# A change to a kernel

A Trainium2 kernel in Tile. Each change is traced through the code before it is run; then its result is given, and at the end why.

## The reference

~~~python
import numpy as np
import jax
import jax.numpy as jnp
def _softmax(x, axis=-1):
    return jax.nn.softmax(x, axis=axis)
def _gelu(x):
    return jax.nn.gelu(x, approximate=True)
def _silu(x):
    return jax.nn.silu(x)
def _sigmoid(x):
    return jax.nn.sigmoid(x)
def _layernorm(x, axis=-1, eps=1e-5):
    m = jnp.mean(x, axis=axis, keepdims=True)
    v = jnp.var(x, axis=axis, keepdims=True)
    return (x - m) / jnp.sqrt(v + eps)
def _scatter_add(tgt, idx, src, axis=0):
    return tgt.at[idx].add(src)
def _segment_sum(src, seg, n):
    return jax.ops.segment_sum(src, seg, n)
kernel_name = 'mk_rec_standalone_d1_rec_730d6a'
def setup_inputs(seed: int = 0):
    np.random.seed(seed)
    _w = jnp.asarray
    def _rec_inputs():
        import jax
        import jax.numpy as jnp
        _rk = jax.random.key(seed)
        r_x = 7.22013e-05 + 1.00017 * jax.random.normal(jax.random.fold_in(_rk, 1), (4096, 32, 64), jnp.float32)
        return r_x
    r_x = _rec_inputs()
    def _L0_rec_setup():
        import jax, jax.numpy as jnp
        import numpy as np
        NUM_FIELDS = 32
        EMBED_DIM = 64
        BATCH = 4096
        key = jax.random.key(seed)
        kx, kw = jax.random.split(key)
        x = jax.random.normal(kx, (BATCH, NUM_FIELDS, EMBED_DIM), dtype=jnp.float32)
        std = float(np.sqrt(2.0 / (EMBED_DIM + EMBED_DIM)))
        W = jax.random.normal(kw, (EMBED_DIM, EMBED_DIM), dtype=jnp.float32) * std
        return {'x': x, 'W': W}
    _L0_rec_all = _L0_rec_setup()
    _L0_rec_in = {k: v for k, v in _L0_rec_all.items() if k in ('W', )}
    del _L0_rec_all
    return {
        "r_x": r_x,
        "L0_rec_W": _L0_rec_in["W"],
    }
def reference(r_x, L0_rec_W):
    import jax
    import jax.numpy as jnp
    def _L0_rec_ref(x, W):
        import jax, jax.numpy as jnp
        import numpy as np
        NUM_FIELDS = 32
        EMBED_DIM = 64
        BATCH = 4096
        vid = jnp.einsum('bfd,de->bfe', x, W)
        F_ = x.shape[1]
        idx_i, idx_j = jnp.triu_indices(F_, k=1)
        return x[:, idx_i, :] * vid[:, idx_j, :]
    y = _L0_rec_ref(r_x, L0_rec_W)
    return y
~~~

## The kernel

This version passes the check below.

~~~python
from contextlib import ExitStack
import concourse.bass as bass
import concourse.tile as tile
from concourse import mybir
from concourse.masks import make_identity
from concourse._compat import with_exitstack
F32 = mybir.dt.float32
ALU = mybir.AluOpType
def field_chunks(nf, most):
    chunks, cur, size = [], [], 0
    for i in range(nf - 1):
        n = nf - 1 - i
        if cur and size + n > most:
            chunks.append((cur, size))
            cur, size = [], 0
        cur.append(i)
        size += n
    chunks.append((cur, size))
    return chunks
@with_exitstack
def pairwise_bilinear_kernel(
    ctx: ExitStack,
    tc: tile.TileContext,
    x: bass.AP,
    w: bass.AP,
    out: bass.AP,
):
    nc = tc.nc
    P = 128
    B, F, D = x.shape
    NT = B // P
    TPB = 4
    GRP = 8
    NGRP = F // (2 * GRP)
    CHUNK = 66
    AHEAD = 2
    const = ctx.enter_context(tc.tile_pool(name="const", bufs=1))
    xpool = ctx.enter_context(tc.tile_pool(name="x", bufs=AHEAD + 1))
    tpool = ctx.enter_context(tc.tile_pool(name="xT", bufs=2))
    vpool = ctx.enter_context(tc.tile_pool(name="vid", bufs=2))
    opool = ctx.enter_context(tc.tile_pool(name="out", bufs=6))
    ps_t = ctx.enter_context(
        tc.tile_pool(name="ps_t", bufs=3, space=bass.MemoryType.PSUM)
    )
    ps_v = ctx.enter_context(
        tc.tile_pool(name="ps_v", bufs=2, space=bass.MemoryType.PSUM)
    )
    def load(t):
        xt = xpool.tile([P, F, D], F32, tag="x", name=f"x_{t}")
        nc.sync.dma_start(out=xt, in_=x[t * P : (t + 1) * P])
        return xt
    loaded = [load(t) for t in range(min(AHEAD, NT))]
    w2 = const.tile([P, D], F32)
    nc.scalar.dma_start(out=w2[0:D, :], in_=w)
    nc.scalar.dma_start(out=w2[D : 2 * D, :], in_=w)
    ident = const.tile([P, P], F32)
    make_identity(nc, ident)
    chunks = field_chunks(F, CHUNK)
    for t in range(NT):
        if t + AHEAD < NT:
            loaded.append(load(t + AHEAD))
        xt = loaded[t]
        xT = tpool.tile([P, F // 2, P], F32, tag="xT", name=f"xT_{t}")
        for g in range(F // 2 // TPB):
            pt = ps_t.tile([P, TPB, P], F32, tag="pt", name=f"pt_{t}_{g}")
            for k in range(TPB):
                f = 2 * (g * TPB + k)
                nc.tensor.transpose(pt[:, k, :], xt[:, f : f + 2, :], ident)
            nc.scalar.copy(xT[:, g * TPB : (g + 1) * TPB, :], pt)
        vid = vpool.tile([P, F // 2, 2, D], F32, tag="vid", name=f"vid_{t}")
        for g in range(NGRP):
            pv = ps_v.tile([P, 2, GRP, D], F32, tag="pv", name=f"pv_{t}_{g}")
            for k in range(GRP):
                pair = g * GRP + k
                for h in range(2):
                    if pair == 0 and h == 0:
                        continue
                    nc.tensor.matmul(
                        pv[:, h, k, :],
                        lhsT=xT[h * D : (h + 1) * D, pair, :],
                        rhs=w2[h * D : (h + 1) * D, :],
                        start=True,
                        stop=True,
                    )
            for h in range(2):
                k0 = 1 if g == 0 and h == 0 else 0
                nc.scalar.copy(
                    vid[:, g * GRP + k0 : (g + 1) * GRP, h, :], pv[:, h, k0:, :]
                )
        vid = vid.rearrange("p g h e -> p (g h) e")
        start = 0
        for c, (fields, size) in enumerate(chunks):
            ot = opool.tile([P, CHUNK, D], F32, tag="o", name=f"o_{t}_{c}")
            at = 0
            for i in fields:
                n = F - 1 - i
                nc.vector.tensor_tensor(
                    ot[:, at : at + n, :],
                    xt[:, i : i + 1, :].to_broadcast([P, n, D]),
                    vid[:, i + 1 :, :],
                    ALU.mult,
                )
                at += n
            nc.sync.dma_start(
                out=out[t * P : (t + 1) * P, start : start + size, :],
                in_=ot[:, :size, :],
            )
            start += size
_INS = ["r_x", "L0_rec_W"]
_OUTS = [((4096, 496, 64), "float32")]
def kernel(**inputs):
    import numpy as _np
    import concourse.bacc as _bacc
    import concourse.tile as _tile
    from concourse import mybir as _mybir
    from concourse.bass_utils import run_bass_kernel_spmd as _run
    nc = _bacc.Bacc("TRN2", target_bir_lowering=False, num_devices=1)
    arrays, args = {}, []
    for name in _INS:
        a = _np.ascontiguousarray(inputs[name])
        arrays[f"in_{name}_dram"] = a
        args.append(nc.dram_tensor(f"in_{name}_dram", a.shape, _mybir.dt.from_np(a.dtype), kind="ExternalInput").ap())
    for i, (shape, dtype) in enumerate(_OUTS):
        dt = _mybir.dt.from_np(_np.dtype(dtype))
        args.append(nc.dram_tensor(f"out_{i}_dram", shape, dt, kind="ExternalOutput").ap())
    with _tile.TileContext(nc) as tc:
        pairwise_bilinear_kernel(tc, *args)
    r = _run(nc, [arrays], core_ids=[0])
    got = tuple(r.results[0][f"out_{i}_dram"] for i in range(len(_OUTS)))
    return got[0]
~~~

## The check

Each version is built for the chip and then run in the instruction-level simulator with its race detector on. The run must end, and the outputs must be finite and agree with the reference within bounds. A version can fail by a data race, a semaphore race, a deadlock, NaN or inf, wrong values, a read of memory that it has not written, or a refusal by the build. The simulator fills memory that was never written with NaN and refuses most reads of bytes that still belong to an earlier tile. Tile gives a tile its slot at its first write; tiles of one tag take their slots in the order in which the code first writes them, while other ready work may be reordered; a deadlock over slots is found when the kernel is built.

## Change 1, to the kernel above

~~~diff
--- before.py
+++ after.py
@@ -6,17 +6,9 @@
 from concourse._compat import with_exitstack
 F32 = mybir.dt.float32
 ALU = mybir.AluOpType
-def field_chunks(nf, most):
-    chunks, cur, size = [], [], 0
-    for i in range(nf - 1):
-        n = nf - 1 - i
-        if cur and size + n > most:
-            chunks.append((cur, size))
-            cur, size = [], 0
-        cur.append(i)
-        size += n
-    chunks.append((cur, size))
-    return chunks
+SLOTS = [(0, 6), (6, 13), (13, 31)]
+FIRST = [(13, 31, [24, 18, 13]), (6, 13, [10, 8, 6]), (0, 6, [4, 2, 0])]
+SECOND = [(0, 6, [2, 4, 6]), (6, 13, [8, 10, 13]), (13, 31, [18, 31])]
 @with_exitstack
 def pairwise_bilinear_kernel(
     ctx: ExitStack,
@@ -28,53 +20,58 @@
     nc = tc.nc
     P = 128
     B, F, D = x.shape
-    NT = B // P
+    NP = F * (F - 1) // 2
+    R = 2
+    G = B // (P * R)
     TPB = 4
-    GRP = 8
-    NGRP = F // (2 * GRP)
-    CHUNK = 66
-    AHEAD = 2
+    GRP = F // 2 // TPB
+    SLOT = 171
+    AHEAD = 3
+    xg = x.rearrange("(g p r) f d -> g p r f d", p=P, r=R)
+    og = out.rearrange("(g p r) n d -> g p r n d", p=P, r=R)
+    off = [i * (F - 1) - i * (i - 1) // 2 for i in range(F)]
     const = ctx.enter_context(tc.tile_pool(name="const", bufs=1))
-    xpool = ctx.enter_context(tc.tile_pool(name="x", bufs=AHEAD + 1))
-    tpool = ctx.enter_context(tc.tile_pool(name="xT", bufs=2))
+    xpool = ctx.enter_context(tc.tile_pool(name="x", bufs=AHEAD))
+    tpool = ctx.enter_context(tc.tile_pool(name="xT", bufs=1))
     vpool = ctx.enter_context(tc.tile_pool(name="vid", bufs=2))
-    opool = ctx.enter_context(tc.tile_pool(name="out", bufs=6))
+    opool = ctx.enter_context(tc.tile_pool(name="out", bufs=3))
     ps_t = ctx.enter_context(
-        tc.tile_pool(name="ps_t", bufs=3, space=bass.MemoryType.PSUM)
+        tc.tile_pool(name="ps_t", bufs=4, space=bass.MemoryType.PSUM)
     )
     ps_v = ctx.enter_context(
         tc.tile_pool(name="ps_v", bufs=2, space=bass.MemoryType.PSUM)
     )
-    def load(t):
-        xt = xpool.tile([P, F, D], F32, tag="x", name=f"x_{t}")
-        nc.sync.dma_start(out=xt, in_=x[t * P : (t + 1) * P])
-        return xt
-    loaded = [load(t) for t in range(min(AHEAD, NT))]
     w2 = const.tile([P, D], F32)
     nc.scalar.dma_start(out=w2[0:D, :], in_=w)
     nc.scalar.dma_start(out=w2[D : 2 * D, :], in_=w)
+    def load(g):
+        xt = xpool.tile([P, R, F, D], F32, tag="x", name=f"x_{g}")
+        if g == 0:
+            h = F // 2
+            nc.sync.dma_start(out=xt[:, 0, h:, :], in_=xg[g][:, 0, h:, :])
+            nc.sync.dma_start(out=xt[:, 0, :h, :], in_=xg[g][:, 0, :h, :])
+            for r in range(1, R):
+                nc.sync.dma_start(out=xt[:, r], in_=xg[g][:, r])
+        else:
+            nc.sync.dma_start(out=xt, in_=xg[g])
+        return xt
+    loaded = [load(g) for g in range(AHEAD)]
     ident = const.tile([P, P], F32)
     make_identity(nc, ident)
-    chunks = field_chunks(F, CHUNK)
-    for t in range(NT):
-        if t + AHEAD < NT:
-            loaded.append(load(t + AHEAD))
-        xt = loaded[t]
-        xT = tpool.tile([P, F // 2, P], F32, tag="xT", name=f"xT_{t}")
-        for g in range(F // 2 // TPB):
-            pt = ps_t.tile([P, TPB, P], F32, tag="pt", name=f"pt_{t}_{g}")
-            for k in range(TPB):
-                f = 2 * (g * TPB + k)
-                nc.tensor.transpose(pt[:, k, :], xt[:, f : f + 2, :], ident)
+    def project(xt, r, tag, order):
+        xT = tpool.tile([P, F // 2, P], F32, tag="xT", name=f"xT_{tag}")
+        vid = vpool.tile([P, F // 2, 2, D], F32, tag="vid", name=f"vid_{tag}")
+        for g in order:
+            pairs = range(g * TPB, (g + 1) * TPB)
+            pt = ps_t.tile([P, TPB, P], F32, tag="pt", name=f"pt_{tag}_{g}")
+            for k, pair in enumerate(pairs):
+                nc.tensor.transpose(
+                    pt[:, k, :], xt[:, r, 2 * pair : 2 * pair + 2, :], ident
+                )
             nc.scalar.copy(xT[:, g * TPB : (g + 1) * TPB, :], pt)
-        vid = vpool.tile([P, F // 2, 2, D], F32, tag="vid", name=f"vid_{t}")
-        for g in range(NGRP):
-            pv = ps_v.tile([P, 2, GRP, D], F32, tag="pv", name=f"pv_{t}_{g}")
-            for k in range(GRP):
-                pair = g * GRP + k
+            pv = ps_v.tile([P, 2, 2 * TPB, D], F32, tag="pv", name=f"pv_{tag}_{g}")
+            for k, pair in enumerate(pairs):
                 for h in range(2):
-                    if pair == 0 and h == 0:
-                        continue
                     nc.tensor.matmul(
                         pv[:, h, k, :],
                         lhsT=xT[h * D : (h + 1) * D, pair, :],
@@ -82,30 +79,45 @@
                         start=True,
                         stop=True,
                     )
-            for h in range(2):
-                k0 = 1 if g == 0 and h == 0 else 0
-                nc.scalar.copy(
-                    vid[:, g * GRP + k0 : (g + 1) * GRP, h, :], pv[:, h, k0:, :]
-                )
-        vid = vid.rearrange("p g h e -> p (g h) e")
-        start = 0
-        for c, (fields, size) in enumerate(chunks):
-            ot = opool.tile([P, CHUNK, D], F32, tag="o", name=f"o_{t}_{c}")
-            at = 0
-            for i in fields:
-                n = F - 1 - i
-                nc.vector.tensor_tensor(
-                    ot[:, at : at + n, :],
-                    xt[:, i : i + 1, :].to_broadcast([P, n, D]),
-                    vid[:, i + 1 :, :],
-                    ALU.mult,
-                )
-                at += n
-            nc.sync.dma_start(
-                out=out[t * P : (t + 1) * P, start : start + size, :],
-                in_=ot[:, :size, :],
+            nc.scalar.copy(
+                vid[:, g * TPB : (g + 1) * TPB].rearrange("p k h e -> p h k e"),
+                pv[:, :, :TPB, :],
             )
-            start += size
+        return vid.rearrange("p g h e -> p (g h) e")
+    def products(xt, vid, ot, base, r, fields):
+        for i in fields:
+            n = F - 1 - i
+            nc.vector.tensor_tensor(
+                ot[:, off[i] - base : off[i] - base + n, :],
+                xt[:, r, i : i + 1, :].to_broadcast([P, n, D]),
+                vid[:, i + 1 :, :],
+                ALU.mult,
+            )
+    for g in range(G):
+        xt = loaded[g]
+        for r in range(R):
+            t = g * R + r
+            first = t == 0
+            vid = project(xt, r, t, range(GRP - 1, -1, -1) if first else range(GRP))
+            plan = FIRST if first else SECOND if t == 1 else None
+            for s, (lo, hi) in enumerate(SLOTS):
+                if plan:
+                    lo, hi, ends = plan[s]
+                else:
+                    ends = [hi]
+                ot = opool.tile([P, SLOT, D], F32, tag="o", name=f"o_{t}_{s}")
+                base = off[lo]
+                at = hi if first else lo
+                for e in ends:
+                    a, b = (e, at) if first else (at, e)
+                    products(xt, vid, ot, base, r, range(b - 1, a - 1, -1) if first else range(a, b))
+                    nc.sync.dma_start(
+                        out=og[g][:, r, off[a] : off[b], :],
+                        in_=ot[:, off[a] - base : off[b] - base, :],
+                    )
+                    at = e
+        if g + AHEAD < G:
+            loaded.append(load(g + AHEAD))
 _INS = ["r_x", "L0_rec_W"]
 _OUTS = [((4096, 496, 64), "float32")]
 def kernel(**inputs):
~~~

### Trace

1. Hunks in order.
- Hunk 1: `field_chunks` is replaced by the tables `SLOTS`, `FIRST`, `SECOND` of field ranges.
- Hunk 2: batch is viewed as `(g p r)` with R=2, G=16; `off` is added; tag "x" becomes [128,2,32,64] with 3 bufs; "xT" 1 buf; "o" 3 bufs; "pt" 4 bufs; `load(0)` is split into three DMAs; `project` interleaves transposes and matmuls per group of 4 pairs; "pv" is [128,2,8,64]; the skip of pair 0, h 0 is removed.
- Hunk 3: the two `pv` copies become one rearranged copy; `products` is added; "o" tiles are [128,171,64]; stores go to `og[g][:, r, off[a]:off[b], :]`; the next load moves to the end of the g trip.

2. Does SBUF fit? Bytes per partition: x 2·32·64·4 = 16384 × 3 = 49152; xT 16·128·4 = 8192 × 1; vid 16·2·64·4 = 8192 × 2 = 16384; o 171·64·4 = 43776 × 3 = 131328; w2 256; ident 512. The sum is 49152 + 8192 + 16384 + 131328 + 768 = 205824 bytes, 201 KiB. The Trainium skill, "SBUF — State Buffer", gives 224 KiB active less 16 KiB of descriptor scratch, about 208 KiB or 212992 bytes. The margin is about 7,000 bytes. The body of `make_identity` is not printed, so any scratch of its own is not counted.

3. Does PSUM fit? `pt` is 4·128·4 = 2048 bytes, one bank, × 4 = 4 banks. `pv` is 2·8·64·4 = 4096 bytes, two banks, × 2 = 4 banks. That is 8 of 8 banks, full but not over.

4. Do the row tiles collide in a bank? `lhsT=xT[h * D : (h + 1) * D, pair, :]` starts at partition 0 or 64, so h=0 and h=1 are different row tiles. The Trainium skill, "PSUM — Partial Sum Buffer", says different row tiles may not write one bank at the same time. `pv[:, h, k, :]` lies at byte h·2048 + k·256 with k = 0..3: h=0 fills bytes 0..1023 of the first bank, h=1 bytes 2048..3071 in the second. The `2 * TPB` in the shape keeps the halves a bank apart. Transposes read all 128 partitions of `xt` and write `pt`, a different tile. Every matmul has `start=True, stop=True`, so nothing accumulates and cleared written-bits do no harm.

5. Does the new copy read unwritten PSUM? `pv[:, :, :TPB, :]` covers h 0..1, k 0..3, exactly the eight blocks written, now including pair 0, h 0. Blocks k 4..7 stay unread. The output view "p k h e -> p h k e" has shape [128,2,4,64], equal to the input; both sides have three free dims with partitions on dim 0. Element (h,k) lands at `vid[:, 4g+k, h]`, field 2(4g+k)+h after the `(g h)` merge. The transpose of `xt[:, r, 2*pair : 2*pair+2, :]` puts field 2·pair on partitions 0..63 and 2·pair+1 on 64..127, matching h. The read spans two banks in one ScalarE instruction; the Trainium skill, "Advanced Engine Details and Errata", states that trn2 allows that.

6. Coverage of `xT` and `vid`. GRP = 32//2//4 = 4. For t=0 the order is 3,2,1,0, otherwise 0..3. Each trip writes `xT[:, 4g:4g+4]` before its matmuls read those pairs, and all 16 pairs of `vid` are written before `project` returns. With one "xT" slot, `xT_{t+1}` waits for the matmuls of t, which depend on nothing later.

7. Are the offsets right? off[i] = 31i − i(i−1)/2: off[2]=61, off[4]=118, off[6]=171, off[8]=220, off[10]=265, off[13]=325, off[18]=405, off[24]=468, off[31]=961−465=496. The step off[i+1]−off[i] is 31−i = n, the row-major order of `triu_indices`. The list has indices 0..31, so `off[31]` exists. Slot sizes are 171−0, 325−171 = 154, 496−325 = 171; none exceeds SLOT = 171.

8. t=0, plan FIRST. s=0: lo 13, base 325, at 31. e=24: (a,b) = (24,31), fields 30..24, `ot` rows 143..170, stored to 468..495. e=18: (18,24), rows 80..142. e=13: (13,18), rows 0..79. s=1: base 171, ranges (10,13), (8,10), (6,8). s=2: base 0, ranges (4,6), (2,4), (0,2). All 31 fields are written once, and each DMA reads only rows off[a]−base..off[b]−base that its `products` call just wrote. Field 30 has n=1 and reads `vid[:, 31:]`.

9. t=1, plan SECOND: (0,2), (2,4), (4,6); (6,8), (8,10), (10,13); (13,18), (18,31). Middle t=14 and last t=31: (0,6), (6,13), (13,31), `ot` rows 0..170, 0..153, 0..170. Rows 154..170 of the middle slot are neither written nor stored. `xg` and `og` share the split `(g p r)`, so batch row 256g+2p+r is read and written under the same (g,p,r). DRAM ranges are disjoint across r, g and field ranges, so stores cannot race with one another.

10. Is `x_0` whole? The three DMAs write r=0 fields 16..31, r=0 fields 0..15, and all of r=1. DMA completion is not in issue order, but each reader depends on the tile writes through Tile's tracking. Both DRAM and SBUF slices keep partitions on dim 0 with contiguous runs of 4096 or 8192 bytes.

11. Can the "x" slots deadlock with `bufs=AHEAD`? `x_0..x_2` take the three slots. `load(g + AHEAD)` now stands after every reader of `x_g` and after the stores of trip g. `x_3` takes the slot of `x_0`, released when the products of t=1 finish; those need `o_1_*` slots, freed by stores of t=0 written earlier on the sync queue. Stores of trip 1 written after `load(3)` are needed by no reader of `x_0`. At g=12 `x_15` is loaded; for g=13..15 the guard is false; `loaded[15]` exists. The chain always points backwards in program order.

12. The other tags. `o_t_s` cycles three slots, each freed by its own last store before the tile three later is first written. `vid_{t+2}` waits for the products of t. `pt` and `pv` are freed by ScalarE copies written ahead of the next allocation. The `w2` DMAs move ahead of the loads and wait on nothing. No explicit semaphore is added or removed. Partial stores from an `ot` overlap later VectorE writes only on disjoint rows.

13. Weighing. No fault is found. The tight points are SBUF at 201 of about 208 KiB and PSUM at 8 of 8 banks; both fit. The riskiest new access is the two-bank read `pv[:, :, :TPB, :]`, closed by the removal of the `continue` and by the shape `[P, 2, 2 * TPB, D]`. The version should build, finish and match the reference.

Verdict before the run: it passes the check (chance of passing: 86 in 100).

### Result

The version passed the check. It also gave the right result on a Trainium2 chip.

## Why change 1 passed

A near version failed with a data race:

~~~text
PsumBankConflict: PSUM bank conflict (core 0): PE WRITE(pv_0_3_100) and the earlier PE WRITE(pv_0_3_100) both use PSUM bank 4, partitions 0-31, and nothing orders them: the earlier instruction is PE instruction #15 and engine PE is only synchronized with PE instructions through #4. PSUM collision: two Tensor Engine matmuls from different row tiles (stationary operands at SBUF partitions 0 and 64, tiling mode 64x128) write the same PSUM bank quadrant (partitions 0-127 and 0-127) without ordering. The PE array runs different row tiles of one tiling mode concurrently; on trn2 this is NRT error 1004 (PSUM_COLLISION) at 4 or more fp32 columns per matmul and silently wrong sums at 1-2 columns.
[cut]
~~~

From that version to this one:

~~~diff
--- before.py
+++ after.py
@@ -40,5 +40,5 @@
     )
     ps_v = ctx.enter_context(
-        tc.tile_pool(name="ps_v", bufs=4, space=bass.MemoryType.PSUM)
+        tc.tile_pool(name="ps_v", bufs=2, space=bass.MemoryType.PSUM)
     )
     w2 = const.tile([P, D], F32)
@@ -70,5 +70,5 @@
                 )
             nc.scalar.copy(xT[:, g * TPB : (g + 1) * TPB, :], pt)
-            pv = ps_v.tile([P, 2, TPB, D], F32, tag="pv", name=f"pv_{tag}_{g}")
+            pv = ps_v.tile([P, 2, 2 * TPB, D], F32, tag="pv", name=f"pv_{tag}_{g}")
             for k, pair in enumerate(pairs):
                 for h in range(2):
@@ -81,5 +81,6 @@
                     )
             nc.scalar.copy(
-                vid[:, g * TPB : (g + 1) * TPB].rearrange("p k h e -> p h k e"), pv
+                vid[:, g * TPB : (g + 1) * TPB].rearrange("p k h e -> p h k e"),
+                pv[:, :, :TPB, :],
             )
         return vid.rearrange("p g h e -> p (g h) e")
~~~

The weak place is the matmul loop in `project`. `lhsT=xT[h * D : (h + 1) * D, pair, :]` starts at partition 0 for h=0 and 64 for h=1, so consecutive matmuls are different row tiles. By the rule quoted in step 4, different row tiles may not write one bank at the same time. The message gives the same rule.

The near version had `[P, 2, TPB, D]`, 2·4·64·4 = 2048 bytes, one bank. Its h=0 blocks lay at bytes 0..1023 and its h=1 blocks at 1024..2047. The message names two PE writes to `pv_0_3_100` in bank 4, with stationary operands at partitions 0 and 64. That is t=0, g=3, the first group of the reversed order. Only h=0 puts the stationary operand at partition 0 and only h=1 at partition 64, so the two instructions are an h=0 and an h=1 matmul of that group.

With `[P, 2, 2 * TPB, D]` the h step is 8·64·4 = 2048 bytes, so each half has its own bank. The original kernel had the same protection through `GRP = 8`. The read `pv[:, :, :TPB, :]` skips the unwritten blocks k 4..7. With `bufs=2` the total is 4 + 2·2 = 8 banks; with `bufs=4` it would be 12 (not run).

The trace in hindsight. Step 4 decided it: it placed h=0 at bytes 0..1023 and h=1 at 2048..3071 and credited `2 * TPB`. Steps 3 and 5 closed the bank count and the unwritten blocks. Step 13 named the two-bank read as the riskiest access, while the near run points at the matmul writes of step 4. Step 2 left out the unprinted `make_identity`; the build settles that 205824 bytes plus any scratch fit. The result also settles the full 8 banks, the three "x" slots of step 11 and, by the chip run, the two-bank ScalarE read.

To carry over. When a change resizes a PSUM tile written by matmuls whose `lhsT` starts at different partitions, compute each row tile's byte offset and confirm they fall in different 2 KiB banks. After padding, recount the banks and check that the copy reads only written blocks.
